# A change to a kernel

A Trainium2 kernel in raw Bass. Each change is traced through the code before it is run; then its result is given, and at the end why.

## The inputs

From the reference program:

~~~python
kernel_name = 'mk_prb_d1_jaxref_r8_4bef2e'
_drawn_inputs = setup_inputs
def setup_inputs(seed: int=0):
    np.random.seed(seed)
    _w = jnp.asarray
    def _L0_attn_setup():
        import jax, jax.numpy as jnp
        import numpy as np
        N_HEAD = 16
        HEAD_SIZE = 128
        EMBED = 128
        MULTI_HEAD_SIZE = HEAD_SIZE // N_HEAD
        B, S = (4, 256)
        key = jax.random.key(seed)
        k1, k2, k3, k4 = jax.random.split(key, 4)
        x = jax.random.normal(k1, (B, S, EMBED), dtype=jnp.float32)
        w_qkv = jax.random.normal(k2, (3 * HEAD_SIZE, EMBED), dtype=jnp.float32) * 0.02
        w_proj = jax.random.normal(k3, (EMBED, HEAD_SIZE), dtype=jnp.float32) * 0.02
        b_proj = jax.random.normal(k4, (EMBED,), dtype=jnp.float32) * 0.02
        return {'x': x, 'w_qkv': w_qkv, 'w_proj': w_proj, 'b_proj': b_proj}
    _L0_attn_in = _L0_attn_setup()
    def _L0_ffn_setup():
        import jax, jax.numpy as jnp
        import numpy as np
        D_IN, D_H, D_OUT = (128, 128, 128)
        D_MOE = 512
        N_EXPERTS = 8
        TOP_K = 2
        key = jax.random.key(seed)
        ks = jax.random.split(key, 10)
        s = lambda d: 1.0 / np.sqrt(d)
        x = jax.random.normal(ks[0], (2, 256, D_IN), dtype=jnp.float32)
        W_in = jax.random.normal(ks[1], (D_IN, D_H), dtype=jnp.float32) * s(D_IN)
        b_in = jnp.zeros((D_H,), jnp.float32)
        W_gate = jax.random.normal(ks[2], (D_H, N_EXPERTS), dtype=jnp.float32) * s(D_H)
        b_gate = jnp.zeros((N_EXPERTS,), jnp.float32)
        W1 = jax.random.normal(ks[3], (N_EXPERTS, D_H, D_MOE), dtype=jnp.float32) * s(D_H)
        b1 = jnp.zeros((N_EXPERTS, D_MOE), jnp.float32)
        W2 = jax.random.normal(ks[4], (N_EXPERTS, D_MOE, D_H), dtype=jnp.float32) * s(D_MOE)
        b2 = jnp.zeros((N_EXPERTS, D_H), jnp.float32)
        W_out = jax.random.normal(ks[5], (D_H, D_OUT), dtype=jnp.float32) * s(D_H)
        b_out = jnp.zeros((D_OUT,), jnp.float32)
        return {'x': x, 'W_in': W_in, 'b_in': b_in, 'W_gate': W_gate, 'b_gate': b_gate, 'W1': W1, 'b1': b1, 'W2': W2, 'b2': b2, 'W_out': W_out, 'b_out': b_out}
    _L0_ffn_in = _L0_ffn_setup()
    _d = {'L0_attn_x': _L0_attn_in['x'], 'L0_attn_w_qkv': _L0_attn_in['w_qkv'], 'L0_attn_w_proj': _L0_attn_in['w_proj'], 'L0_attn_b_proj': _L0_attn_in['b_proj'], 'L0_ffn_W_in': _L0_ffn_in['W_in'], 'L0_ffn_b_in': _L0_ffn_in['b_in'], 'L0_ffn_W_gate': _L0_ffn_in['W_gate'], 'L0_ffn_b_gate': _L0_ffn_in['b_gate'], 'L0_ffn_W1': _L0_ffn_in['W1'], 'L0_ffn_b1': _L0_ffn_in['b1'], 'L0_ffn_W2': _L0_ffn_in['W2'], 'L0_ffn_b2': _L0_ffn_in['b2'], 'L0_ffn_W_out': _L0_ffn_in['W_out'], 'L0_ffn_b_out': _L0_ffn_in['b_out']}
    _x0 = _d['L0_attn_x']
    _d['L0_attn_x'] = jax.random.normal(jax.random.fold_in(jax.random.key(seed), 1), (1, 2048, 128), dtype=_x0.dtype)
    del _x0
    return _d
def setup_inputs(seed=0):
    import zlib
    import numpy as np
    out = dict(_drawn_inputs(seed))
    spreads = {'L0_ffn_b_in': (0.0, 0.1),
     'L0_ffn_b_gate': (0.0, 0.1),
     'L0_ffn_b1': (0.0, 0.492),
     'L0_ffn_b2': (0.0, 0.356),
     'L0_ffn_b_out': (0.0, 0.1)}
    factors = {'L0_attn_w_qkv': 8.0, 'L0_attn_w_proj': 8.0, 'L0_attn_b_proj': 8.994}
    for name, (base, spread) in spreads.items():
        noise = np.random.default_rng([zlib.crc32(name.encode()), seed]).standard_normal(out[name].shape)
        drawn = base * np.exp(spread * noise) if base else spread * noise
        out[name] = jnp.asarray(drawn.astype(out[name].dtype))
    for name, factor in factors.items():
        out[name] = (out[name] * factor).astype(out[name].dtype)
    return out
~~~

## The kernel

This version passes the check below. Parts that the changes do not touch are left out, as marked.

~~~python
import concourse.bass as bass
from concourse import mybir
from contextlib import ExitStack
FP32 = mybir.dt.float32
FP32R = mybir.dt.float32r
I32 = mybir.dt.int32
ALU = mybir.AluOpType
ACT = mybir.ActivationFunctionType
AX = mybir.AxisListType
def attention_moe_kernel(nc, x, w_qkv, w_proj, b_proj, w_in, b_in, w_gate, b_gate,
                         w1, b1, w2, b2, w_out, b_out, out):
    P = 128
    S, D = x.shape[1], x.shape[2]
    NT = S // P
    NE, _, DM = w1.shape
    HC = DM // P
    BK = 512
    NR = S // BK
    TB = BK // P
    TOPK = 2
    SL = P
    MT = (TOPK * S + NE * (SL - 1)) // SL
    MS = MT + 1
    ER = 2 * DM + D + HC
    HW = D + NE
    HEADS = 16
    SCALE = 1.0 / float(D // HEADS) ** 0.5
    EPS = 1e-5
    LOWEST = -3.0e38
    GROUPS = [(256 * g, 256) for g in range(8)]
    PRE = 4
    WHOLE = 4
    PAIR_STEP = [[4, 5, 5, 6]] + 6 * [[1, 2, 4, 5]] + [[]]
    NG = len(GROUPS)
    SIZE = [n for _, n in GROUPS]
    CH = [BK // n for n in SIZE]
    STEPS = [NT // c for c in CH]
    FIRST = [sum(STEPS[:g]) for g in range(NG + 1)]
    TILES = [n // P for n in SIZE]
    PAIRS = [2 * t for t in TILES]
    FIRST_PAIR = [sum(PAIRS[:g]) for g in range(NG + 1)]
    ROUNDS = [t // 2 for t in TILES]
    FIRST_ROUND = [sum(ROUNDS[:g]) for g in range(NG + 1)]
    BASE_B = FIRST[PRE]
    LAST = FIRST[NG]
    PLAIN = FIRST[WHOLE]
    BY_DVE = [2, 2, 3, 3]
    NORMED = [sum(BY_DVE[:r + 1]) for r in range(NR)]
    BARE, UNTIED = 4, 2
    STAGE_AT = [20, 23, 26, 29]
    def group_of(i):
        return max(g for g in range(NG) if FIRST[g] <= i)
    def pairs_at(g, k):
        return [m for m, at in enumerate(PAIR_STEP[g]) if at == k]
    def weighed_at(s):
        return [j for j in range(NT) if 4 + (13 * (j + 1)) // 8 == s]
    BLOCK_AT = {14: 0, 22: 1, 26: 2, 31: 3}
    ctx = ExitStack()
    with ctx:
        def sb(name, shape, dt=FP32):
            return ctx.enter_context(nc.sbuf_tensor(name, shape, dt))
        def sem(name):
            return ctx.enter_context(nc.semaphore(name))
        def raw(ap):
            return ap.bitcast(FP32)
        slots_in = nc.dram_tensor("slots_in", (MT * SL, D), FP32, kind="Internal").ap()
        slots_out = nc.dram_tensor("slots_out", (MT * SL, D), FP32, kind="Internal").ap()
        x_sb = sb("x_sb", [P, NT, D])
        xn = sb("xn", [P, NT, D])
        xn_hi = sb("xn_hi", [P, NT, D], FP32R)
        xn_lo = sb("xn_lo", [P, NT, D], FP32R)
        xnT_hi = sb("xnT_hi", [P, S], FP32R)
        xnT_lo = sb("xnT_lo", [P, S], FP32R)
        hl = sb("hl", [P, NT, HW])
        q_hi = sb("q_hi", [P, 2, BK], FP32R)
        q_lo = sb("q_lo", [P, 2, BK], FP32R)
        pf = sb("pf", [P, 3, BK])
        ph = sb("ph", [P, 3, BK], FP32R)
        pl = sb("pl", [P, 3, BK], FP32R)
        ut = sb("ut", [P, BK])
        o_sb = sb("o_sb", [P, 2, 2, D])
        wtab = sb("wtab", [P, NE, ER])
        wst = sb("wst", [P, 4, ER])
        mid = sb("mid", [P, 2, HC, SL])
        xg = sb("xg", [P, 8, D])
        xgT = sb("xgT", [P, 2, SL])
        y_sb = sb("y_sb", [P, 4, D])
        cT = sb("cT", [P, BK])
        ident = sb("ident", [P, HW])
        less0 = sb("less0", [P, P])
        tri = sb("tri", [P, P])
        ones = sb("ones", [P, P])
# ... lines 93 to 116 left out
        lg = sb("lg", [P, NT, NE])
        eq = sb("eq", [P, NT, NE])
        choice = sb("choice", [P, TOPK, NT, NE])
        slot_f = sb("slot_f", [P, TOPK, NT])
        both = sb("both", [P, NT, NE])
# ... lines 122 to 124 left out
        cum = sb("cum", [P, NE, NT])
        thr = sb("thr", [P, NT])
        over = sb("over", [P, NE, NT])
        tiles_e = sb("tiles_e", [P, NE])
        tiles_c = sb("tiles_c", [P, NE])
        tiles_x = sb("tiles_x", [P, NE])
        tile_no = sb("tile_no", [P, MS])
        cmp = sb("cmp", [P, MS, NE])
        texp_f = sb("texp_f", [P, MS])
        texp = sb("texp", [P, MS], I32)
        top1 = sb("top1", [P, NT])
        top2 = sb("top2", [P, NT])
        pick = sb("pick", [P, NT])
# ... lines 138 to 145 left out
        ps = ctx.enter_context(nc.psum_tensor("ps", [P, 8, BK], FP32))
        MX, UB, MA, MB = 3, 5, 6, 7
        Z = {n: sem(n) for n in """
# ... lines 149 to 152 left out
            scattered
            q_done q_hi_ready q_lo_ready max_done max_read neg_max_ready row_done row_ready
            st_done ph_done pf_done lo_done pv_done ut_copied out_done rinv_link o_ready proj_done x_added
            staged xgT_done xgT_ready l1_done mid_act_ready mid_dve_ready y_done y_ready
            z_weighed c_ready cT_done cT_copied wo_done moe_added stored
            """.split()}
        s_x = [sem(f"x_loaded{r}") for r in range(NR)]
        s_xg = [sem(f"xg_loaded{r}") for r in range(8)]
        s_y = [sem(f"y_stored{r}") for r in range(4)]
        s_z = [sem(f"z_loaded{j}") for j in range(NT)]
        def st_bank(i):
            return i % 3 if i < BASE_B else (i - BASE_B + 2) % 3
        def keys(i):
            g = group_of(i)
            k = i - FIRST[g]
            return [CH[g] * k + h for h in range(CH[g])]
        def cols(g, h):
            return slice(SIZE[g] * h, SIZE[g] * (h + 1))
        def pair_bank(g, m):
            return 2 + 2 * (m % 2) if g == 0 else MX
        def hl_banks(r):
            b = (4, 0, 0, 2)[r]
            return ps[:, b:b + 2, 0:2 * HW].rearrange("p b (j n) -> p b j n", n=HW)
        def y_bank(t):
            return UB if t % 2 == 0 else MB
        block = ctx.enter_context(nc.Block())
        @block.sync
        def _(sp):
# ... lines 181 to 190 left out
            RZ = MT * SL // P
# ... lines 192 to 202 left out
            sp.dma_start(wtab[:, :, 2 * DM:2 * DM + D], b2.rearrange("(a e) d -> a e d", a=1).to_broadcast([P, NE, D])
                         ).then_inc(Z["tab_loaded"], 16)
            xg_src = slots_in.rearrange("(t p) d -> t p d", p=P)
            y_dst = slots_out.rearrange("(t p) d -> t p d", p=P)
            def load_xg(t):
                if t >= 8:
                    sp.wait_ge(Z["xgT_done"], t - 7)
                sp.dma_start(xg[:, t % 8, :], xg_src[t]).then_inc(s_xg[t % 8], 16)
            def store_y(t):
                sp.wait_ge(Z["y_ready"], t + 1)
                sp.dma_start(y_dst[t], y_sb[:, t % 4, :]).then_inc(s_y[t % 4], 16)
            sp.wait_ge(Z["scattered"], 16 * TOPK * NT)
            for t in range(8):
                load_xg(t)
# ... lines 217 to 228 left out
        def _(pool):
# ... lines 230 to 236 left out
            pool.tensor_copy(less0[:, :], ident[:, 0:P]).then_inc(Z["consts"], 1)
            pool.tensor_copy(wvT[:, D:D + 1], ident[:, 0:1]).then_inc(Z["consts"], 1)
# ... lines 239 to 244 left out
            pool.memset(first_tile[:, :, :], 1.0).then_inc(Z["consts"], 1)
            pool.iota(desc[:, :], pattern=[[-1, NE]], base=NE, channel_multiplier=0,
                      allow_small_or_imprecise_dtypes=True).then_inc(Z["consts"], 1)
            pool.iota(thr[:, :], pattern=[[SL, NT]], base=0, channel_multiplier=0,
                      allow_small_or_imprecise_dtypes=True).then_inc(Z["consts"], 1)
            pool.iota(tile_no[:, :], pattern=[[1, MS]], base=0, channel_multiplier=0,
                      allow_small_or_imprecise_dtypes=True).then_inc(Z["consts"], 1)
            pool.wait_ge(Z["consts"], 12)
            pool.wait_ge(Z["ones_ready"], 1)
            pool.affine_select(out=tri[:, :], in_=ones[:, :], compare_op=ALU.is_gt, fill=0.0,
                               base=0, pattern=[[1, P]], channel_multiplier=-1).then_inc(Z["consts"], 1)
# ... lines 256 to 272 left out
            def load_experts(first, n):
                _, values = nc.values_load_multi_w_load_instructions(
                    texp[0:1, first:first + n], engines=[pool.engine], min_val=0, max_val=NE - 1,
                    skip_runtime_bounds_check_because="a count of experts that is clamped to the last one")
                experts.update({first + k: v for k, v in enumerate(values)})
            def stage(t):
                if t >= 4:
                    pool.wait_ge(Z["y_ready"], t - 3)
                pool.tensor_copy(wst[:, t % 4, :], wtab[:, bass.ds(experts[t], 1), :].rearrange("p a n -> p (a n)")
                                 ).then_inc(Z["staged"], 1)
            pool.wait_ge(Z["zeroed"], 16 * 3)
            pool.wait_ge(Z["slots_ready"], 1)
            for n in range(TOPK * NT):
# ... lines 286 to 290 left out
                if n in STAGE_AT:
                    if n == STAGE_AT[0]:
                        pool.wait_ge(Z["experts_ready"], 1)
                        pool.wait_ge(Z["tab_loaded"], 16 * (2 * NE + 1))
                        pool.wait_ge(Z["wT_copied"], 5)
                        load_experts(0, 8)
                    stage(STAGE_AT.index(n))
            for t in range(4, MT):
                if t % 8 == 0:
                    load_experts(t, min(8, MS - t))
                stage(t)
            pool.wait_ge(Z["staged"], MT)
            for h in range(4):
                pool.wait_ge(s_y[h], 16 * ((MT + 3 - h) // 4))
            def weigh(j):
                pool.wait_ge(s_z[j], 32)
                pool.tensor_scalar(z[:, j, 0, :], z[:, j, 0, :], gate1[:, j:j + 1], None, ALU.mult).then_inc(Z["z_weighed"], 1)
# ... lines 308 to 317 left out
        def _(act):
# ... lines 319 to 369 left out
            def step(i):
                act.wait_ge(Z["st_done"], i + 1)
                if i >= PLAIN:
                    act.activation(ph[:, i % 3, :], ps[:, st_bank(i), :], ACT.Exp).then_inc(Z["ph_done"], 1)
                act.activation(pf[:, i % 3, :], ps[:, st_bank(i), :], ACT.Exp).then_inc(Z["pf_done"], 1)
            def copy_u(g):
                n = SIZE[g]
                act.wait_ge(Z["pv_done"], g + 1)
                if g >= 1:
                    act.wait_ge(Z["out_done"], FIRST_ROUND[g])
                act.activation(ut[:, 0:n].rearrange("e (p j) -> e j p", j=NT),
                               ps[:, UB, 0:n].rearrange("e (j p) -> e j p", j=NT), ACT.Copy).then_inc(Z["ut_copied"], 1)
# ... lines 382 to 397 left out
            def xgT_copy(t):
                act.wait_ge(Z["xgT_done"], t + 1)
                if t >= 2:
                    act.wait_ge(Z["l1_done"], 2 * (t - 1))
                act.activation(xgT[:, t % 2, :], ps[:, 4, 0:SL], ACT.Copy).then_inc(Z["xgT_ready"], 1)
            def mid_relu(t):
                act.wait_ge(Z["l1_done"], 2 * t + 1)
                if t >= 2:
                    act.wait_ge(Z["y_done"], t - 1)
                for c in range(2):
                    last = act.activation(mid[:, t % 2, c, :], ps[:, 2 * (t % 2), SL * c:SL * (c + 1)], ACT.Relu,
                                          bias=wst[:, t % 4, 2 * DM + D + c:2 * DM + D + c + 1])
                last.then_inc(Z["mid_act_ready"], 1)
            xgT_copy(0)
            copy_u(PRE - 1)
            xgT_copy(1)
            mid_relu(0)
# ... lines 415 to 418 left out
                    mid_relu(t + 1)
                else:
                    step(BASE_B)
            def cT_copy(b):
                act.wait_ge(Z["cT_done"], b + 1)
                if b >= 1:
                    act.wait_ge(Z["wo_done"], b)
                act.activation(cT[:, :], ps[:, MX, :], ACT.Copy).then_inc(Z["cT_copied"], 1)
# ... lines 427 to 437 left out
        def _(dve):
            count = {"ln": 0, "route": 0, "rinv": 0}
            def link(key, inst):
                count[key] += 1
                s = Z[key + "_link"]
                inst.then_inc(s, 1)
                dve.wait_ge(s, count[key])
# ... lines 445 to 493 left out
            def q_low(g):
                dve.wait_ge(Z["q_hi_ready"], g + 1)
                dve.tensor_tensor(q_lo[:, g % 2, 0:SIZE[g]], ps[:, MA, 0:SIZE[g]], raw(q_hi[:, g % 2, 0:SIZE[g]]),
                                  ALU.subtract).then_inc(Z["q_lo_ready"], 1)
            def pair_max(g, m):
                b = pair_bank(g, m)
                dve.wait_ge(Z["max_done"], FIRST_PAIR[g] + m + 1)
                dve.tensor_reduce(part_max[:, g % 2, m // 2, m % 2:m % 2 + 1], ps[:, b:b + 2, :], AX.XY,
                                  ALU.max).then_inc(Z["max_read"], 1)
            def row_max(g):
                dve.wait_ge(Z["max_read"], FIRST_PAIR[g + 1])
                dve.tensor_reduce(neg_max[:, g % 2, 0:TILES[g]], part_max[:, g % 2, 0:TILES[g], :], AX.X, ALU.max,
                                  negate=True).then_inc(Z["neg_max_ready"], 1)
            def low(i):
                dve.wait_ge(Z["pf_done"], i + 1)
                dve.tensor_tensor(pl[:, i % 3, :], pf[:, i % 3, :], raw(ph[:, i % 3, :]), ALU.subtract).then_inc(Z["lo_done"], 1)
# ... lines 510 to 518 left out
            def add_out(g):
                first = GROUPS[g][0] // P
                at = x_sb[:, first:first + TILES[g], :]
                dve.wait_ge(Z["proj_done"], FIRST_ROUND[g + 1])
                dve.wait_ge(Z["x_biased"], 1 + first + TILES[g])
                return dve.tensor_tensor(at, ps[:, MB, 0:SIZE[g]].rearrange("p (j e) -> p j e", e=D), at, ALU.add)
# ... lines 525 to 527 left out
            def pick_first(c):
                link("route", dve.tensor_tensor(eq[every], eq[every], desc[:, :].unsqueeze(1).to_broadcast([P, NT, NE]), ALU.mult))
                link("route", dve.tensor_reduce(pick[:, :], eq[every], AX.X, ALU.max))
                return dve.tensor_tensor(choice[:, c, :, :], eq[every], bc_e(pick), ALU.is_equal)
            def route_first():
                dve.wait_ge(Z["hl_ready"], NR)
                dve.wait_ge(Z["b1_loaded"], 16 * 2)
                link("route", dve.tensor_tensor(lg[every], hl[:, :, D:HW], bg_sb[:, :].unsqueeze(1).to_broadcast([P, NT, NE]), ALU.add))
                link("route", dve.tensor_reduce(top1[:, :], lg[every], AX.X, ALU.max))
                link("route", dve.tensor_tensor(eq[every], lg[every], bc_e(top1), ALU.is_equal))
                link("route", pick_first(0))
            def route_second():
                link("route", dve.scalar_tensor_tensor(out=lg[every], in0=choice[:, 0, :, :], scalar=LOWEST, in1=lg[every],
                                                       op0=ALU.mult, op1=ALU.add))
                link("route", dve.tensor_reduce(top2[:, :], lg[every], AX.X, ALU.max))
                link("route", dve.tensor_tensor(eq[every], lg[every], bc_e(top2), ALU.is_equal))
                dve.tensor_tensor(gap[:, :], top2[:, :], top1[:, :], ALU.subtract).then_inc(Z["gap_ready"], 1)
                link("route", pick_first(1))
                dve.tensor_tensor(both[every], choice[:, 0, :, :], choice[:, 1, :, :], ALU.add).then_inc(Z["both_ready"], 1)
            def route_slots():
                dve.wait_ge(Z["prefix_done"], 1)
                below, total = [ps[:, MB, P * k:P * (k + 1)].rearrange("p (j e) -> p j e", e=NE) for k in (1, 2)]
                flat = "p e j -> p (e j)"
                link("route", dve.tensor_copy(tot[every], total.rearrange("p j e -> p e j")))
                link("route", dve.tensor_tensor_scan(cum[every].rearrange(flat), first_tile[every].rearrange(flat),
                                                     tot[every].rearrange(flat), 0.0, ALU.mult, ALU.add))
                link("route", dve.tensor_tensor(over[every], cum[:, :, NT - 1:NT].to_broadcast([P, NE, NT]),
                                                thr[:, :].unsqueeze(1).to_broadcast([P, NE, NT]), ALU.is_gt))
                dve.tensor_tensor(cum[every], cum[every], tot[every], ALU.subtract)
                link("route", dve.tensor_reduce(tiles_e[:, :], over[every], AX.X, ALU.add))
                link("route", dve.tensor_tensor_scan(tiles_c[:, :], ones[:, 0:NE], tiles_e[:, :], 0.0, ALU.mult, ALU.add))
                link("route", dve.tensor_tensor(tiles_x[:, :], tiles_c[:, :], tiles_e[:, :], ALU.subtract))
                link("route", dve.scalar_tensor_tensor(out=cum[every], in0=tiles_x[:, :].unsqueeze(2).to_broadcast([P, NE, NT]),
                                                       scalar=float(SL), in1=cum[every], op0=ALU.mult, op1=ALU.add))
                dve.tensor_tensor(lg[every], below, cum[every].rearrange("p e j -> p j e"), ALU.add).then_inc(Z["prefix_read"], 1)
                dve.wait_ge(Z["prefix_read"], 1)
                link("route", dve.tensor_tensor(choice[:, :, :, :], choice[:, :, :, :],
                                                lg[every].unsqueeze(1).to_broadcast([P, TOPK, NT, NE]), ALU.mult))
                link("route", dve.tensor_reduce(slot_f[:, :, :], choice[:, :, :, :], AX.X, ALU.add))
                dve.tensor_copy(slots[:, :, :], slot_f[:, :, :]).then_inc(Z["slots_ready"], 1)
            def route_experts():
                link("route", dve.tensor_tensor(cmp[every], tile_no[:, :].unsqueeze(2).to_broadcast([P, MS, NE]),
                                                tiles_c[:, :].unsqueeze(1).to_broadcast([P, MS, NE]), ALU.is_ge))
                link("route", dve.tensor_reduce(texp_f[:, :], cmp[every], AX.X, ALU.add))
                dve.tensor_scalar(texp[:, :], texp_f[:, :], float(NE - 1), None, ALU.min).then_inc(Z["experts_ready"], 1)
            def route_gates():
                dve.wait_ge(Z["e2_ready"], 1)
                link("route", dve.tensor_scalar(den[:, :], e2[:, :], 1.0, None, ALU.add))
                link("route", dve.reciprocal(gate1[:, :], den[:, :]))
                dve.tensor_tensor(gate2[:, :], e2[:, :], gate1[:, :], ALU.mult).then_inc(Z["gates_ready"], 1)
            q_low(0)
            for m in range(PAIRS[0]):
                pair_max(0, m)
            row_max(0)
            dve.wait_ge(Z["consts"], 14)
            route_first()
            route_second()
            def tail(g, k):
                if k in (2, 4) and (k - 2) // 2 < ROUNDS[g - 1]:
                    scale_out(g - 1, (k - 2) // 2)
                if k == 1 + 2 * ROUNDS[g - 1]:
                    add_out(g - 1).then_inc(Z["x_added"], 1)
            for g in range(PRE):
                for k in range(STEPS[g]):
                    for m in pairs_at(g, k):
                        pair_max(g + 1, m)
                    if k == PAIR_STEP[g][-1]:
                        row_max(g + 1)
                    if FIRST[g] + k >= PLAIN:
                        low(FIRST[g] + k)
                    if k == 0:
                        q_low(g + 1)
                    if g > 0:
                        tail(g, k)
                    if g == 0 and k == 3:
                        route_slots()
                    if g == 1 and k == 0:
                        route_experts()
                    if g == 1 and k == 1:
                        route_gates()
            def mid_relu(t):
                dve.wait_ge(Z["l1_done"], 2 * t + 2)
                if t >= 2:
                    dve.wait_ge(Z["y_done"], t - 1)
                for c in range(2, HC):
                    last = dve.tensor_scalar(mid[:, t % 2, c, :], ps[:, 2 * (t % 2) + 1, SL * (c - 2):SL * (c - 1)],
                                             wst[:, t % 4, 2 * DM + D + c:2 * DM + D + c + 1], 0.0, ALU.add, ALU.max)
                last.then_inc(Z["mid_dve_ready"], 1)
            def y_add(t):
                dve.wait_ge(Z["y_done"], t + 1)
                if t >= 4:
                    dve.wait_ge(s_y[t % 4], 16 * (t // 4))
                dve.tensor_tensor(y_sb[:, t % 4, :], ps[:, y_bank(t), 0:D], wst[:, t % 4, 2 * DM:2 * DM + D],
                                  ALU.add).then_inc(Z["y_ready"], 1)
            mid_relu(0)
            for t in range(MT):
                if t + 1 < MT:
# ... lines 625 to 664 left out
        def _(pe):
# ... lines 666 to 768 left out
            def values(i):
                g = group_of(i)
                first, final = i == FIRST[g], i == FIRST[g + 1] - 1
                dst = ps[:, UB, 0:SIZE[g]]
                if first and g == PRE:
                    pe.wait_ge(Z["y_ready"], MT)
                elif first and g > 0:
                    pe.wait_ge(Z["ut_copied"], g)
                if g < WHOLE:
                    pe.wait_ge(Z["pf_done"], i + 1)
                    for h, c in enumerate(keys(i)):
                        last = pe.matmul(dst, xn[:, c, :], pf[:, i % 3, cols(g, h)], start=(first and h == 0),
                                         stop=(final and h == CH[g] - 1))
                    if final:
                        last.then_inc(Z["pv_done"], 1)
                    return
                pe.wait_ge(Z["ph_done"], i - PLAIN + 1)
                if g == WHOLE:
                    pe.wait_ge(Z["xnn_lo_ready"], keys(i)[-1] // TB + 1)
                for h, c in enumerate(keys(i)):
                    pe.matmul(dst, xn_hi[:, c, :], ph[:, i % 3, cols(g, h)], start=(first and h == 0), stop=False)
                    pe.matmul(dst, xn_lo[:, c, :], ph[:, i % 3, cols(g, h)], start=False, stop=False)
                pe.wait_ge(Z["lo_done"], i - PLAIN + 1)
                for h, c in enumerate(keys(i)):
                    last = pe.matmul(dst, xn_hi[:, c, :], pl[:, i % 3, cols(g, h)], start=False,
                                     stop=(final and h == CH[g] - 1))
                if final:
                    last.then_inc(Z["pv_done"], 1)
# ... lines 797 to 809 left out
            def project(g, r):
                n = FIRST_ROUND[g] + r
                pe.wait_ge(Z["o_ready"], n + 1)
                if r == 0:
                    pe.wait_ge(Z["x_added"], g)
                    if g == 0:
                        pe.wait_ge(Z["prefix_read"], 1)
                    if g == PRE:
                        pe.wait_ge(Z["y_ready"], MT)
                for k in range(2):
                    at = P * (2 * r + k)
                    last = pe.matmul(ps[:, MB, at:at + P], o_sb[:, n % 2, k, :], wpT[:, :], start=True, stop=True)
                last.then_inc(Z["proj_done"], 1)
# ... lines 823 to 868 left out
            def xg_transpose(t):
                pe.wait_ge(s_xg[t % 8], 16 * (t // 8 + 1))
                if t == 0:
                    pe.wait_ge(Z["max_read"], FIRST_PAIR[PRE + 1])
                else:
                    pe.wait_ge(Z["xgT_ready"], t)
                pe.transpose(ps[:, 4, 0:SL], xg[:, t % 8, :], ident[:, 0:P]).then_inc(Z["xgT_done"], 1)
            def layer1(t):
                pe.wait_ge(Z["staged"], t + 1)
                pe.wait_ge(Z["xgT_ready"], t + 1)
                if t < 2:
                    pe.wait_ge(Z["pf_done"], BASE_B)
                else:
                    pe.wait_ge(Z["mid_act_ready"], t - 1)
                    pe.wait_ge(Z["mid_dve_ready"], t - 1)
                for h in range(2):
                    for c in (2 * h, 2 * h + 1):
                        last = pe.matmul(ps[:, 2 * (t % 2) + h, SL * (c % 2):SL * (c % 2 + 1)],
                                         wst[:, t % 4, P * c:P * (c + 1)], xgT[:, t % 2, :], start=True, stop=True)
                    last.then_inc(Z["l1_done"], 1)
            def layer2(t):
                pe.wait_ge(Z["mid_act_ready"], t + 1)
                pe.wait_ge(Z["mid_dve_ready"], t + 1)
                if t == 0:
                    pe.wait_ge(Z["ut_copied"], PRE)
                elif t == 1:
                    pe.wait_ge(Z["x_added"], PRE)
                else:
                    pe.wait_ge(Z["y_ready"], t - 1)
                for c in range(HC):
                    last = pe.matmul(ps[:, y_bank(t), 0:D], mid[:, t % 2, c, :], wst[:, t % 4, DM + D * c:DM + D * (c + 1)],
                                     start=(c == 0), stop=(c == HC - 1))
                last.then_inc(Z["y_done"], 1)
            xg_transpose(0)
            values(BASE_B - 2)
            xg_transpose(1)
            values(BASE_B - 1)
            layer1(0)
            for t in range(MT):
# ... lines 908 to 918 left out
                if t == 1:
                    for r in range(ROUNDS[PRE - 1]):
                        project(PRE - 1, r)
                layer2(t)
            def moe_transpose(b, pairs):
                pe.wait_ge(Z["c_ready"], TB * (b + 1))
                pe.wait_ge(Z["max_read"], pairs)
                for j in range(TB):
                    last = pe.transpose(ps[:, MX, P * j:P * (j + 1)], z[:, TB * b + j, 0, :], ident[:, 0:P])
                last.then_inc(Z["cT_done"], 1)
# ... lines 929 to 962 left out
_INS = ['L0_attn_x', 'L0_attn_w_qkv', 'L0_attn_w_proj', 'L0_attn_b_proj', 'L0_ffn_W_in', 'L0_ffn_b_in',
        'L0_ffn_W_gate', 'L0_ffn_b_gate', 'L0_ffn_W1', 'L0_ffn_b1', 'L0_ffn_W2', 'L0_ffn_b2', 'L0_ffn_W_out',
        'L0_ffn_b_out']
_OUTS = [((1, 2048, 128), 'float32')]
def kernel(**inputs):
# ... lines 968 to 973 left out
    for name in _INS:
        a = _np.ascontiguousarray(inputs[name])
        arrays[f"in_{name}_dram"] = a
        args.append(nc.dram_tensor(f"in_{name}_dram", a.shape, _mybir.dt.from_np(a.dtype), kind="ExternalInput").ap())
    for i, (shape, dtype) in enumerate(_OUTS):
        dt = _mybir.dt.from_np(_np.dtype(dtype))
        args.append(nc.dram_tensor(f"out_{i}_dram", shape, dt, kind="ExternalOutput").ap())
# ... lines 981 to 984 left out
~~~

## The check

Each version is built for the chip and then run in the instruction-level simulator with its race detector on. The run must end, and the outputs must be finite and agree with the reference within bounds. A version can fail by a data race, a semaphore race, a deadlock, NaN or inf, wrong values, a read of memory that it has not written, or a refusal by the build. The simulator fills memory that was never written with NaN and refuses most reads of bytes that still belong to an earlier tile.

## Change 1, to the kernel above

~~~diff
--- before.py
+++ after.py
@@ -19,8 +19,21 @@
     TB = BK // P
     TOPK = 2
     SL = P
-    MT = (TOPK * S + NE * (SL - 1)) // SL
-    MS = MT + 1
+    HU = SL // 2
+    NF = TOPK * S // SL
+    NU = (TOPK * S + NE * (HU - 1)) // HU - 2 * NF
+    ND = (NU + 1) // 2
+    MT = NF + ND
+    MS = NF + 2 * ND
+    DOUBLE_AT = [8, 16, 24, 32]
+    ORDER = []
+    for _t in range(MT):
+        ORDER.append(NF + DOUBLE_AT.index(_t) if _t in DOUBLE_AT else _t - sum(d < _t for d in DOUBLE_AT))
+    HALVES = [0 if n < NF else min(2, NU - 2 * (n - NF)) for n in ORDER]
+    RING = 6
+    ENTRY = [sum(max(1, HALVES[q]) for q in range(_t)) for _t in range(MT + 1)]
+    TILE_OF = [max(_t for _t in range(MT) if ENTRY[_t] <= n) for n in range(ENTRY[MT])]
+    NW = ENTRY[MT]
     ER = 2 * DM + D + HC
     HW = D + NE
     HEADS = 16
@@ -30,7 +43,7 @@
     GROUPS = [(256 * g, 256) for g in range(8)]
     PRE = 4
     WHOLE = 4
-    PAIR_STEP = [[4, 5, 5, 6]] + 6 * [[1, 2, 4, 5]] + [[]]
+    PAIR_STEP = [[2, 4, 5, 6]] + 6 * [[1, 2, 4, 5]] + [[]]
     NG = len(GROUPS)
     SIZE = [n for _, n in GROUPS]
     CH = [BK // n for n in SIZE]
@@ -72,15 +85,15 @@
         xnT_hi = sb("xnT_hi", [P, S], FP32R)
         xnT_lo = sb("xnT_lo", [P, S], FP32R)
         hl = sb("hl", [P, NT, HW])
-        q_hi = sb("q_hi", [P, 2, BK], FP32R)
-        q_lo = sb("q_lo", [P, 2, BK], FP32R)
+        q_hi = sb("q_hi", [P, 2, max(SIZE)], FP32R)
+        q_lo = sb("q_lo", [P, 2, max(SIZE)], FP32R)
         pf = sb("pf", [P, 3, BK])
         ph = sb("ph", [P, 3, BK], FP32R)
         pl = sb("pl", [P, 3, BK], FP32R)
         ut = sb("ut", [P, BK])
         o_sb = sb("o_sb", [P, 2, 2, D])
         wtab = sb("wtab", [P, NE, ER])
-        wst = sb("wst", [P, 4, ER])
+        wst = sb("wst", [P, RING, ER])
         mid = sb("mid", [P, 2, HC, SL])
         xg = sb("xg", [P, 8, D])
         xgT = sb("xgT", [P, 2, SL])
@@ -128,9 +141,17 @@
         tiles_e = sb("tiles_e", [P, NE])
         tiles_c = sb("tiles_c", [P, NE])
         tiles_x = sb("tiles_x", [P, NE])
+        left_e = sb("left_e", [P, NE])
+        halves_e = sb("halves_e", [P, NE])
+        halves_c = sb("halves_c", [P, NE])
+        full_end = sb("full_end", [P, NE])
+        shift = sb("shift", [P, NE])
         tile_no = sb("tile_no", [P, MS])
+        half_no = sb("half_no", [P, MS])
         cmp = sb("cmp", [P, MS, NE])
         texp_f = sb("texp_f", [P, MS])
+        texp_h = sb("texp_h", [P, MS])
+        texp_b = sb("texp_b", [P, MS])
         texp = sb("texp", [P, MS], I32)
         top1 = sb("top1", [P, NT])
         top2 = sb("top2", [P, NT])
@@ -153,7 +174,7 @@
             scattered
             q_done q_hi_ready q_lo_ready max_done max_read neg_max_ready row_done row_ready
             st_done ph_done pf_done lo_done pv_done ut_copied out_done rinv_link o_ready proj_done x_added
-            staged xgT_done xgT_ready l1_done mid_act_ready mid_dve_ready y_done y_ready
+            staged xgT_done xgT_ready l1_done mid_act_ready mid_dve_ready yT_done yT_copied y_done y_ready
             z_weighed c_ready cT_done cT_copied wo_done moe_added stored
             """.split()}
         s_x = [sem(f"x_loaded{r}") for r in range(NR)]
@@ -173,6 +194,13 @@
         def hl_banks(r):
             b = (4, 0, 0, 2)[r]
             return ps[:, b:b + 2, 0:2 * HW].rearrange("p b (j n) -> p b j n", n=HW)
+        def parts(t):
+            if HALVES[t] == 0:
+                return [(ENTRY[t], 0, slice(0, SL))]
+            return [(ENTRY[t] + h, HU * h, slice(HU * h, HU * (h + 1))) for h in range(HALVES[t])]
+        def yT_at(t):
+            d = ORDER[t] - NF
+            return cT[:, SL * d:SL * d + HU * HALVES[t]]
         def y_bank(t):
             return UB if t % 2 == 0 else MB
         block = ctx.enter_context(nc.Block())
@@ -207,10 +235,11 @@
             def load_xg(t):
                 if t >= 8:
                     sp.wait_ge(Z["xgT_done"], t - 7)
-                sp.dma_start(xg[:, t % 8, :], xg_src[t]).then_inc(s_xg[t % 8], 16)
+                sp.dma_start(xg[:, t % 8, :], xg_src[ORDER[t]]).then_inc(s_xg[t % 8], 16)
             def store_y(t):
                 sp.wait_ge(Z["y_ready"], t + 1)
-                sp.dma_start(y_dst[t], y_sb[:, t % 4, :]).then_inc(s_y[t % 4], 16)
+                n = HU if HALVES[t] == 1 else SL
+                sp.dma_start(y_dst[ORDER[t], 0:n, :], y_sb[0:n, t % 4, :]).then_inc(s_y[t % 4], 16)
             sp.wait_ge(Z["scattered"], 16 * TOPK * NT)
             for t in range(8):
                 load_xg(t)
@@ -245,11 +274,16 @@
             pool.memset(first_tile[:, :, :], 1.0).then_inc(Z["consts"], 1)
             pool.iota(desc[:, :], pattern=[[-1, NE]], base=NE, channel_multiplier=0,
                       allow_small_or_imprecise_dtypes=True).then_inc(Z["consts"], 1)
-            pool.iota(thr[:, :], pattern=[[SL, NT]], base=0, channel_multiplier=0,
+            pool.iota(thr[:, :], pattern=[[SL, NT]], base=HU, channel_multiplier=0,
                       allow_small_or_imprecise_dtypes=True).then_inc(Z["consts"], 1)
-            pool.iota(tile_no[:, :], pattern=[[1, MS]], base=0, channel_multiplier=0,
+            pool.iota(tile_no[:, 0:NF], pattern=[[1, NF]], base=0, channel_multiplier=0,
                       allow_small_or_imprecise_dtypes=True).then_inc(Z["consts"], 1)
-            pool.wait_ge(Z["consts"], 12)
+            pool.iota(tile_no[:, NF:MS].rearrange("p (d h) -> p d h", h=2), pattern=[[1, ND], [0, 2]], base=NF, channel_multiplier=0,
+                      allow_small_or_imprecise_dtypes=True).then_inc(Z["consts"], 1)
+            pool.memset(half_no[:, 0:NF], float(NE)).then_inc(Z["consts"], 1)
+            pool.iota(half_no[:, NF:MS], pattern=[[-1, 2 * ND]], base=NU - 1, channel_multiplier=0,
+                      allow_small_or_imprecise_dtypes=True).then_inc(Z["consts"], 1)
+            pool.wait_ge(Z["consts"], 15)
             pool.wait_ge(Z["ones_ready"], 1)
             pool.affine_select(out=tri[:, :], in_=ones[:, :], compare_op=ALU.is_gt, fill=0.0,
                                base=0, pattern=[[1, P]], channel_multiplier=-1).then_inc(Z["consts"], 1)
@@ -275,10 +309,17 @@
                     texp[0:1, first:first + n], engines=[pool.engine], min_val=0, max_val=NE - 1,
                     skip_runtime_bounds_check_because="a count of experts that is clamped to the last one")
                 experts.update({first + k: v for k, v in enumerate(values)})
-            def stage(t):
-                if t >= 4:
-                    pool.wait_ge(Z["y_ready"], t - 3)
-                pool.tensor_copy(wst[:, t % 4, :], wtab[:, bass.ds(experts[t], 1), :].rearrange("p a n -> p (a n)")
+            def stage(n):
+                t = TILE_OF[n]
+                at = ORDER[t] if HALVES[t] == 0 else NF + 2 * (ORDER[t] - NF) + n - ENTRY[t]
+                if n == ENTRY[t]:
+                    if HALVES[t]:
+                        load_experts(at, HALVES[t])
+                    elif ORDER[t] % 8 == 0:
+                        load_experts(at, 8)
+                if n >= RING:
+                    pool.wait_ge(Z["y_ready"], TILE_OF[n - RING] + 1)
+                pool.tensor_copy(wst[:, n % RING, :], wtab[:, bass.ds(experts[at], 1), :].rearrange("p a n -> p (a n)")
                                  ).then_inc(Z["staged"], 1)
             pool.wait_ge(Z["zeroed"], 16 * 3)
             pool.wait_ge(Z["slots_ready"], 1)
@@ -293,13 +334,10 @@
                         pool.wait_ge(Z["experts_ready"], 1)
                         pool.wait_ge(Z["tab_loaded"], 16 * (2 * NE + 1))
                         pool.wait_ge(Z["wT_copied"], 5)
-                        load_experts(0, 8)
                     stage(STAGE_AT.index(n))
-            for t in range(4, MT):
-                if t % 8 == 0:
-                    load_experts(t, min(8, MS - t))
-                stage(t)
-            pool.wait_ge(Z["staged"], MT)
+            for n in range(len(STAGE_AT), NW):
+                stage(n)
+            pool.wait_ge(Z["staged"], NW)
             for h in range(4):
                 pool.wait_ge(s_y[h], 16 * ((MT + 3 - h) // 4))
             def weigh(j):
@@ -404,10 +442,14 @@
                 act.wait_ge(Z["l1_done"], 2 * t + 1)
                 if t >= 2:
                     act.wait_ge(Z["y_done"], t - 1)
-                for c in range(2):
-                    last = act.activation(mid[:, t % 2, c, :], ps[:, 2 * (t % 2), SL * c:SL * (c + 1)], ACT.Relu,
-                                          bias=wst[:, t % 4, 2 * DM + D + c:2 * DM + D + c + 1])
+                for n, w, rows in parts(t):
+                    for c in range(2):
+                        last = act.activation(mid[:, t % 2, c, rows], ps[:, 2 * (t % 2), SL * c + w:SL * c + w + rows.stop - rows.start],
+                                              ACT.Relu, bias=wst[:, n % RING, 2 * DM + D + c:2 * DM + D + c + 1])
                 last.then_inc(Z["mid_act_ready"], 1)
+            def yT_copy(t):
+                act.wait_ge(Z["yT_done"], 1 + ORDER[t] - NF)
+                act.activation(yT_at(t), ps[:, MA, 0:HU * HALVES[t]], ACT.Copy).then_inc(Z["yT_copied"], 1)
             xgT_copy(0)
             copy_u(PRE - 1)
             xgT_copy(1)
@@ -419,6 +461,8 @@
                     mid_relu(t + 1)
                 else:
                     step(BASE_B)
+                if HALVES[t]:
+                    yT_copy(t)
             def cT_copy(b):
                 act.wait_ge(Z["cT_done"], b + 1)
                 if b >= 1:
@@ -544,31 +588,54 @@
                 dve.tensor_tensor(gap[:, :], top2[:, :], top1[:, :], ALU.subtract).then_inc(Z["gap_ready"], 1)
                 link("route", pick_first(1))
                 dve.tensor_tensor(both[every], choice[:, 0, :, :], choice[:, 1, :, :], ALU.add).then_inc(Z["both_ready"], 1)
-            def route_slots():
+            def below():
+                return ps[:, MB, P:2 * P].rearrange("p (j e) -> p j e", e=NE)
+            def route_slots_a():
                 dve.wait_ge(Z["prefix_done"], 1)
-                below, total = [ps[:, MB, P * k:P * (k + 1)].rearrange("p (j e) -> p j e", e=NE) for k in (1, 2)]
+                total = ps[:, MB, 2 * P:3 * P].rearrange("p (j e) -> p j e", e=NE)
                 flat = "p e j -> p (e j)"
                 link("route", dve.tensor_copy(tot[every], total.rearrange("p j e -> p e j")))
                 link("route", dve.tensor_tensor_scan(cum[every].rearrange(flat), first_tile[every].rearrange(flat),
                                                      tot[every].rearrange(flat), 0.0, ALU.mult, ALU.add))
                 link("route", dve.tensor_tensor(over[every], cum[:, :, NT - 1:NT].to_broadcast([P, NE, NT]),
                                                 thr[:, :].unsqueeze(1).to_broadcast([P, NE, NT]), ALU.is_gt))
+                link("route", dve.tensor_reduce(tiles_e[:, :], over[every], AX.X, ALU.add))
+                link("route", dve.scalar_tensor_tensor(out=left_e[:, :], in0=tiles_e[:, :], scalar=-float(SL),
+                                                       in1=cum[:, :, NT - 1], op0=ALU.mult, op1=ALU.add))
                 dve.tensor_tensor(cum[every], cum[every], tot[every], ALU.subtract)
-                link("route", dve.tensor_reduce(tiles_e[:, :], over[every], AX.X, ALU.add))
-                link("route", dve.tensor_tensor_scan(tiles_c[:, :], ones[:, 0:NE], tiles_e[:, :], 0.0, ALU.mult, ALU.add))
-                link("route", dve.tensor_tensor(tiles_x[:, :], tiles_c[:, :], tiles_e[:, :], ALU.subtract))
+                dve.tensor_tensor_scan(tiles_c[:, :], ones[:, 0:NE], tiles_e[:, :], 0.0, ALU.mult, ALU.add)
+                link("route", dve.tensor_scalar(halves_e[:, :], left_e[:, :], 0.0, None, ALU.is_gt))
+                dve.tensor_tensor(tiles_x[:, :], tiles_c[:, :], tiles_e[:, :], ALU.subtract)
+                dve.tensor_scalar(full_end[:, :], tiles_c[:, :], float(SL), None, ALU.mult)
+                link("route", dve.tensor_tensor_scan(halves_c[:, :], ones[:, 0:NE], halves_e[:, :], 0.0, ALU.mult, ALU.add))
                 link("route", dve.scalar_tensor_tensor(out=cum[every], in0=tiles_x[:, :].unsqueeze(2).to_broadcast([P, NE, NT]),
                                                        scalar=float(SL), in1=cum[every], op0=ALU.mult, op1=ALU.add))
-                dve.tensor_tensor(lg[every], below, cum[every].rearrange("p e j -> p j e"), ALU.add).then_inc(Z["prefix_read"], 1)
+            def route_slots_b():
+                link("route", dve.tensor_tensor(shift[:, :], halves_c[:, :], halves_e[:, :], ALU.subtract))
+                link("route", dve.scalar_tensor_tensor(out=shift[:, :], in0=shift[:, :], scalar=-float(HU), in1=full_end[:, :],
+                                                       op0=ALU.mult, op1=ALU.subtract))
+                link("route", dve.tensor_scalar(shift[:, :], shift[:, :], float(HU * (2 * NF + NU - 1)), None, ALU.add))
+                dve.tensor_tensor(lg[every], below(), cum[every].rearrange("p e j -> p j e"), ALU.add).then_inc(Z["prefix_read"], 1)
                 dve.wait_ge(Z["prefix_read"], 1)
+                link("route", dve.tensor_tensor(eq[every], lg[every], full_end[:, :].unsqueeze(1).to_broadcast([P, NT, NE]), ALU.is_ge))
+                link("route", dve.tensor_tensor(eq[every], eq[every], shift[:, :].unsqueeze(1).to_broadcast([P, NT, NE]), ALU.mult))
+                link("route", dve.tensor_tensor(lg[every], lg[every], eq[every], ALU.add))
+            def route_slots_c():
                 link("route", dve.tensor_tensor(choice[:, :, :, :], choice[:, :, :, :],
                                                 lg[every].unsqueeze(1).to_broadcast([P, TOPK, NT, NE]), ALU.mult))
                 link("route", dve.tensor_reduce(slot_f[:, :, :], choice[:, :, :, :], AX.X, ALU.add))
                 dve.tensor_copy(slots[:, :, :], slot_f[:, :, :]).then_inc(Z["slots_ready"], 1)
             def route_experts():
-                link("route", dve.tensor_tensor(cmp[every], tile_no[:, :].unsqueeze(2).to_broadcast([P, MS, NE]),
-                                                tiles_c[:, :].unsqueeze(1).to_broadcast([P, MS, NE]), ALU.is_ge))
-                link("route", dve.tensor_reduce(texp_f[:, :], cmp[every], AX.X, ALU.add))
+                def no_less(t, of, out):
+                    link("route", dve.tensor_tensor(cmp[every], t[:, :].unsqueeze(2).to_broadcast([P, MS, NE]),
+                                                    of[:, :].unsqueeze(1).to_broadcast([P, MS, NE]), ALU.is_ge))
+                    link("route", dve.tensor_reduce(out[:, :], cmp[every], AX.X, ALU.add))
+                no_less(tile_no, tiles_c, texp_f)
+                no_less(half_no, halves_c, texp_h)
+                link("route", dve.tensor_tensor(texp_h[:, :], texp_h[:, :], texp_f[:, :], ALU.subtract))
+                link("route", dve.tensor_scalar(texp_b[:, :], texp_f[:, :], float(NE), None, ALU.is_ge))
+                link("route", dve.tensor_tensor(texp_h[:, :], texp_h[:, :], texp_b[:, :], ALU.mult))
+                link("route", dve.tensor_tensor(texp_f[:, :], texp_f[:, :], texp_h[:, :], ALU.add))
                 dve.tensor_scalar(texp[:, :], texp_f[:, :], float(NE - 1), None, ALU.min).then_inc(Z["experts_ready"], 1)
             def route_gates():
                 dve.wait_ge(Z["e2_ready"], 1)
@@ -579,7 +646,7 @@
             for m in range(PAIRS[0]):
                 pair_max(0, m)
             row_max(0)
-            dve.wait_ge(Z["consts"], 14)
+            dve.wait_ge(Z["consts"], 17)
             route_first()
             route_second()
             def tail(g, k):
@@ -589,18 +656,22 @@
                     add_out(g - 1).then_inc(Z["x_added"], 1)
             for g in range(PRE):
                 for k in range(STEPS[g]):
+                    if g == 0 and k == 3:
+                        route_slots_a()
                     for m in pairs_at(g, k):
                         pair_max(g + 1, m)
+                        if g == 0 and m == 1:
+                            route_slots_b()
                     if k == PAIR_STEP[g][-1]:
                         row_max(g + 1)
+                        if g == 0:
+                            route_slots_c()
                     if FIRST[g] + k >= PLAIN:
                         low(FIRST[g] + k)
                     if k == 0:
                         q_low(g + 1)
                     if g > 0:
                         tail(g, k)
-                    if g == 0 and k == 3:
-                        route_slots()
                     if g == 1 and k == 0:
                         route_experts()
                     if g == 1 and k == 1:
@@ -609,16 +680,20 @@
                 dve.wait_ge(Z["l1_done"], 2 * t + 2)
                 if t >= 2:
                     dve.wait_ge(Z["y_done"], t - 1)
-                for c in range(2, HC):
-                    last = dve.tensor_scalar(mid[:, t % 2, c, :], ps[:, 2 * (t % 2) + 1, SL * (c - 2):SL * (c - 1)],
-                                             wst[:, t % 4, 2 * DM + D + c:2 * DM + D + c + 1], 0.0, ALU.add, ALU.max)
+                for n, w, rows in parts(t):
+                    for c in range(2, HC):
+                        at = SL * (c - 2) + w
+                        last = dve.tensor_scalar(mid[:, t % 2, c, rows], ps[:, 2 * (t % 2) + 1, at:at + rows.stop - rows.start],
+                                                 wst[:, n % RING, 2 * DM + D + c:2 * DM + D + c + 1], 0.0, ALU.add, ALU.max)
                 last.then_inc(Z["mid_dve_ready"], 1)
             def y_add(t):
                 dve.wait_ge(Z["y_done"], t + 1)
                 if t >= 4:
                     dve.wait_ge(s_y[t % 4], 16 * (t // 4))
-                dve.tensor_tensor(y_sb[:, t % 4, :], ps[:, y_bank(t), 0:D], wst[:, t % 4, 2 * DM:2 * DM + D],
-                                  ALU.add).then_inc(Z["y_ready"], 1)
+                for n, _, rows in parts(t):
+                    last = dve.tensor_tensor(y_sb[rows, t % 4, :], ps[rows, y_bank(t), 0:D], wst[rows, n % RING, 2 * DM:2 * DM + D],
+                                             ALU.add)
+                last.then_inc(Z["y_ready"], 1)
             mid_relu(0)
             for t in range(MT):
                 if t + 1 < MT:
@@ -874,7 +949,7 @@
                     pe.wait_ge(Z["xgT_ready"], t)
                 pe.transpose(ps[:, 4, 0:SL], xg[:, t % 8, :], ident[:, 0:P]).then_inc(Z["xgT_done"], 1)
             def layer1(t):
-                pe.wait_ge(Z["staged"], t + 1)
+                pe.wait_ge(Z["staged"], ENTRY[t + 1])
                 pe.wait_ge(Z["xgT_ready"], t + 1)
                 if t < 2:
                     pe.wait_ge(Z["pf_done"], BASE_B)
@@ -882,9 +957,11 @@
                     pe.wait_ge(Z["mid_act_ready"], t - 1)
                     pe.wait_ge(Z["mid_dve_ready"], t - 1)
                 for h in range(2):
-                    for c in (2 * h, 2 * h + 1):
-                        last = pe.matmul(ps[:, 2 * (t % 2) + h, SL * (c % 2):SL * (c % 2 + 1)],
-                                         wst[:, t % 4, P * c:P * (c + 1)], xgT[:, t % 2, :], start=True, stop=True)
+                    for n, w, rows in parts(t):
+                        for c in (2 * h, 2 * h + 1):
+                            at = SL * (c % 2) + w
+                            last = pe.matmul(ps[:, 2 * (t % 2) + h, at:at + rows.stop - rows.start],
+                                             wst[:, n % RING, P * c:P * (c + 1)], xgT[:, t % 2, rows], start=True, stop=True)
                     last.then_inc(Z["l1_done"], 1)
             def layer2(t):
                 pe.wait_ge(Z["mid_act_ready"], t + 1)
@@ -896,9 +973,23 @@
                 else:
                     pe.wait_ge(Z["y_ready"], t - 1)
                 for c in range(HC):
-                    last = pe.matmul(ps[:, y_bank(t), 0:D], mid[:, t % 2, c, :], wst[:, t % 4, DM + D * c:DM + D * (c + 1)],
+                    last = pe.matmul(ps[:, y_bank(t), 0:D], mid[:, t % 2, c, :], wst[:, ENTRY[t] % RING, DM + D * c:DM + D * (c + 1)],
                                      start=(c == 0), stop=(c == HC - 1))
                 last.then_inc(Z["y_done"], 1)
+            def layer2_halves(t):
+                pe.wait_ge(Z["mid_act_ready"], t + 1)
+                pe.wait_ge(Z["mid_dve_ready"], t + 1)
+                if ORDER[t] == NF:
+                    pe.wait_ge(Z["o_ready"], FIRST_ROUND[PRE])
+                for n, _, rows in parts(t):
+                    for c in range(HC):
+                        last = pe.matmul(ps[:, MA, rows], wst[:, n % RING, DM + D * c:DM + D * (c + 1)], mid[:, t % 2, c, rows],
+                                         start=(c == 0), stop=(c == HC - 1))
+                last.then_inc(Z["yT_done"], 1)
+            def turn_halves(t):
+                pe.wait_ge(Z["yT_copied"], 1 + ORDER[t] - NF)
+                pe.wait_ge(Z["y_ready"], t - 1)
+                pe.transpose(ps[0:HU * HALVES[t], y_bank(t), 0:D], yT_at(t), ident[:, 0:P]).then_inc(Z["y_done"], 1)
             xg_transpose(0)
             values(BASE_B - 2)
             xg_transpose(1)
@@ -919,7 +1010,12 @@
                 if t == 1:
                     for r in range(ROUNDS[PRE - 1]):
                         project(PRE - 1, r)
-                layer2(t)
+                if t >= 1 and HALVES[t - 1]:
+                    turn_halves(t - 1)
+                if HALVES[t]:
+                    layer2_halves(t)
+                else:
+                    layer2(t)
             def moe_transpose(b, pairs):
                 pe.wait_ge(Z["c_ready"], TB * (b + 1))
                 pe.wait_ge(Z["max_read"], pairs)
~~~

### Trace

1. Hunks in order.
- Constants: `HU, NF, NU, ND, MT, MS, DOUBLE_AT, ORDER, HALVES, RING, ENTRY, TILE_OF, NW`, and `PAIR_STEP[0]`.
- SBUF: `q_hi`/`q_lo` narrower, `wst` 4 to 6 slots, eight small tiles. New semaphores `yT_done` and `yT_copied`; helpers `parts`, `yT_at`.
- SP: loads and stores permuted by `ORDER`; a single half stores 64 rows.
- Pool: `thr` base, two-part `tile_no`, `half_no`, `consts` 15; `stage(n)` by entry.
- ACT: `mid_relu` by parts; `yT_copy` from bank MA to `cT`.
- DVE: routing in three parts, half slots, new expert numbers, `consts` 17; relu and `y_add` by parts.
- PE: `layer1` by parts, `layer2_halves` into MA, `turn_halves` into UB, one trip late.

2. Numbers. NF = 4096/128 = 32. NU = 4600//64 - 64 = 7, ND = 4, MT = 36, MS = 40. `ORDER` gives t=8→32, 16→33, 24→34, 32→35; t=9→8 and t=35→31, a permutation of 0..35. `HALVES` is 2,2,2,1 at those four. `ENTRY[8]`=8, `ENTRY[9]`=10, `ENTRY[36]`=39 = NW.

3. Can the slots overflow? `thr` = 64+128j, so c in (64,192] gives one full tile and c in (128,192] also a half. Each expert uses ceil(c/64) units, and the sum is at most 4600//64 = 71. Full tiles fill upward from unit 0; half i sits at unit 70-i. With 2F+H ≤ 71 they never meet. At c=2048, j=15 gives 1984 < 2048, so 16 tiles and no half. The top row is 4543, inside 36·128 = 4608.

4. Eight halves are possible, and only seven units lie at or past 64. The eighth lands at unit 63, inside tile 31. Which expert does tile 31 get? F ≤ 31 there, so `texp_f` = 8 for tile 31. `half_no` = 8 makes `texp_h` = 8; the result 8 is clamped to 7. The eighth half, with all experts having one, is expert 7's. Correct.

5. More than 32 full tiles: `tile_no` 32,32,33,33,... gives `texp_f` < 8, `texp_b` = 0, so both halves take the full tile's expert. Otherwise `texp_b` = 1 and the sum is `texp_h`. For entry 38 (the single half), `half_no` = 0, which is unit 70. Entry index in `stage`: 32+2·3+0 = 38. Agreement.

6. Slot arithmetic: `shift` = -64·(halves before) - `full_end` + 64·70. Rows with `lg >= full_end` gain it, giving offset in the half plus 64·(70-i). Unchosen rows are multiplied by a zero in `choice`.

7. DVE read-after-write. The Trainium skill (VectorE: DVE Perf Modes) warns that the drain alone does not protect it. `left_e` is linked before `halves_e`. The unlinked `cum` subtract and `tiles_c` scan come before the linked `halves_e`; VectorE is FIFO, so its wait covers them before `tiles_x` and `full_end` read `tiles_c`. Those two come before the linked `halves_c`, which covers `tiles_x` for the `cum` update. `shift` is linked three times; `lg` is guarded by `prefix_read`; `eq` and `lg` updates are linked. `cmp` is reused only after a linked reduce.

8. `below` is now read at k=4, later than `total`. Can PE overwrite MB between? `project(0, r)` has `pe.wait_ge(Z["prefix_read"], 1)`, incremented by that read. No other printed writer intervenes.

9. `pair_max(1,0)` moves to k=2, ahead of `route_slots_a`. It needs q of group 1; `q_low(1)` is at k=0 and later groups pair at k=1. `step_pair`, `pair` and `prefix` are left out. In the printed lines `both_ready` precedes the loop, so no cycle appears.

10. `consts`: three Pool increments added before the wait, 12→15, and the later two give 17. DVE waits 17. `tile_no` and `half_no` are written in full: 0:32 and 32:40 each.

11. Staging. Loads: t=0,9,18,27 load 8; t=8,16,24,32 load 2,2,2,1, 39 values against 40 before. At t=17, `ORDER` 15 still uses the value loaded at t=9, under its own key. `stage(6)` waits `y_ready` ≥ 1; `stage(14)` replaces entry 8, part of tile 8, and waits ≥ 9; `stage(38)` replaces entry 32, tile 29, and waits ≥ 30. `y_ready` follows every reader of that tile's weights. `TILE_OF` closes slot reuse.

12. Does the late turn deadlock? The PE and ACT loop heads are partly left out; the visible tails show work for t+1 before t. PE trip 8: `layer1(9)`, `layer2_halves(8)`. ACT: `mid_relu(9)` needs `y_done` 8, from trip 7; then `yT_copy(8)`. PE trip 9: `layer1(10)` needs `staged` 12, so `stage(11)` needs `y_ready` 6; and mid semaphores 9, given a trip earlier. `turn_halves(8)` needs `yT_copied` 1 and `y_ready` 7, then raises `y_done` to 9. Only then does `mid_relu(10)` need 9. `layer2(9)` needs `y_ready` 8, from tile 7. The last, t=32, turns in trip 33 < 36.

13. Half math. `matmul(ps[:, MA, rows], W2 chunk, mid)` gives y transposed, [128,64]; the second group clears bits over the bank, but the first group is finished and its data stays. ACT copies 128 (or 64) columns. The transpose of [128,64] writes ps[0:64, UB, 0:128]. `y_add` for the second half starts all operands at partition 64, one quadrant, legal for VectorE with one PSUM input.

14. Bank MA. First use waits `o_ready` ≥ 4, the scaled outputs of group 3. Later uses follow PE's own wait on `yT_copied`. `scale_out`, `out_rows` and `q_high` are left out, so these MA users are not visible. Bank UB at t=8: `y_ready` ≥ 7 covers `y_add(6)`.

15. `cT`: four disjoint ranges 128d. `cT_copy(0)` waits `cT_done`, raised by a PE transpose later than every turn; the skill's TensorE page says matmuls complete in program order. Closed.

16. `mid[:,0]` at t=10 is rewritten after `y_done` 9, which follows `layer2_halves(8)` on PE. Closed by the same order.

17. Stores: each s_y gets 9 stores, matching (39-h)//4 = 9. Rows 4544..4607 of `slots_out` stay unwritten, and no slot number reaches them. Zeroing of `slots_in` scales with `RZ` = 36 in unprinted lines, and the printed wait still expects three DMAs.

18. Space: +9248 (`wst`) +640 (small tiles) -4096 (q) = +5792 bytes per partition. Part of the allocations is left out, so no total can be formed; the printed ones sum to about 165 KB before the change, out of about 213 KB usable.

19. Forecast: no fault followed from a printed line. The riskiest new access is the deferred use of MA and UB, closed by `pe.wait_ge(Z["yT_copied"], ...)` and `pe.wait_ge(Z["y_ready"], t - 1)`. The remaining risk is in unprinted bank users around the earlier pair and in space. A pass is expected.

Verdict before the run: it passes the check (chance of passing: 82 in 100).

### Result

The version failed with a data race.

~~~text
PsumBankConflict: PSUM bank conflict (core 0): Activation READ(ps) and the earlier PE WRITE(ps) both use PSUM bank 2, partitions 0-31, and nothing orders them: the earlier instruction is PE instruction #795 and engine Activation is only synchronized with PE instructions through #783.
Prior Instruction I-3447 :  PE Matmult out=[dt.float32@ps_set+1280:[[4096, 128], [1, 256]]] in=[dt.float32r@q_lo_set:[[512, 128], [1, 256]], dt.float32r@xnT_hi_set+128:[[2048, 128], [1, 128]]] start_tensor_calc=False stop_tensor_calc=True tile_size=(128, 128) tile_position=(0, 0)  update:S[st_done]++1
Current Instruction I-1325 : ACT Activation wait:S[y_done]>=34 out=[dt.float32@mid_set+512:[[1024, 128], [1, 128]]] in=[dt.float32@ps_set+1024:[[4096, 128], [1, 128]], dt.float32@wst_set+3464:[[6936, 128], [1, 1]], 1, 0] func=ActivationFunctionType.Relu 
~~~

## Trying a fix

The current instruction waits `y_done` >= 34 and reads `ps_set+1024` (bank 2) and `wst_set+3464`, which is slot 2, entry 38: `mid_relu(35)` on ACT. The prior one, PE #795, is a score matmul at `ps_set+1280`, also bank 2, raising `st_done`. `st_bank(BASE_B)` is 2, and ACT replaces the next tile's relu by `step(BASE_B)` on its last trip, so PE likely issues those scores in trip 35, before `layer2(35)` waits for the relus. The old `MT` was 39: tile 38 used banks 0 and 1, leaving bank 2 free. The change's `MT` = 36 ends on odd tile 35, in banks 2 and 3. The last tile can again use 0 and 1. Counting parity from the end in `layer1` and both `mid_relu` does so, leaving the later score banks alone.

~~~diff
--- before.py
+++ after.py
@@ -202,4 +202,6 @@
             d = ORDER[t] - NF
             return cT[:, SL * d:SL * d + HU * HALVES[t]]
+        def l1_bank(t):
+            return 2 * ((MT - 1 - t) % 2)
         def y_bank(t):
             return UB if t % 2 == 0 else MB
@@ -445,5 +447,5 @@
                 for n, w, rows in parts(t):
                     for c in range(2):
-                        last = act.activation(mid[:, t % 2, c, rows], ps[:, 2 * (t % 2), SL * c + w:SL * c + w + rows.stop - rows.start],
+                        last = act.activation(mid[:, t % 2, c, rows], ps[:, l1_bank(t), SL * c + w:SL * c + w + rows.stop - rows.start],
                                               ACT.Relu, bias=wst[:, n % RING, 2 * DM + D + c:2 * DM + D + c + 1])
                 last.then_inc(Z["mid_act_ready"], 1)
@@ -684,5 +686,5 @@
                     for c in range(2, HC):
                         at = SL * (c - 2) + w
-                        last = dve.tensor_scalar(mid[:, t % 2, c, rows], ps[:, 2 * (t % 2) + 1, at:at + rows.stop - rows.start],
+                        last = dve.tensor_scalar(mid[:, t % 2, c, rows], ps[:, l1_bank(t) + 1, at:at + rows.stop - rows.start],
                                                  wst[:, n % RING, 2 * DM + D + c:2 * DM + D + c + 1], 0.0, ALU.add, ALU.max)
                 last.then_inc(Z["mid_dve_ready"], 1)
@@ -961,5 +963,5 @@
                         for c in (2 * h, 2 * h + 1):
                             at = SL * (c % 2) + w
-                            last = pe.matmul(ps[:, 2 * (t % 2) + h, at:at + rows.stop - rows.start],
+                            last = pe.matmul(ps[:, l1_bank(t) + h, at:at + rows.stop - rows.start],
                                              wst[:, n % RING, P * c:P * (c + 1)], xgT[:, t % 2, rows], start=True, stop=True)
                     last.then_inc(Z["l1_done"], 1)
~~~

Tile 35 moves to banks 0 and 1. Tile 34 holds banks 2 and 3, and `layer2(34)` waits for its relus before trip 35. Tile 0 now starts in 2 and 3: `pf_done` >= `BASE_B` covers the scores, and the `max_read` wait in `xg_transpose(0)` covers bank 3. No count or space changes. A left-out user of bank 2 or 3 near tile 0, or a later hidden fault, is the remaining risk; a pass is likely. Chance of passing: 88 in 100.

The patched version passed the check.

The pass confirms that the last tile and the scores of `BASE_B` no longer share a bank without order; which trip issues those scores stays a guess at left-out lines, and the patched version was not run on a chip. The patch cures the fault by placement: no wait is added, and no overlap or part of the change is given up. `st_bank` is another place where the banks could be kept apart.

## Why change 1 failed

The deciding rule is from the Trainium skill's PSUM page: two engines on one bank and quadrant must be ordered, whichever columns they use. Before the change, bank 2 last belonged to tile 37, and PE awaited its relus in `layer2(37)`, a trip before the last. A chip could be harmed: a collision error, or a relu of scores (not run).

The trace in hindsight. No step visited `return i % 3 if i < BASE_B else (i - BASE_B + 2) % 3`. Step 2 computed `MT` = 36 but never set it beside the old value, (4096 + 1016)//128 = 39, so the parity flip went unseen.

Step 12 holds as far as it goes, but stops short. It followed the last double tile, t=32, to its turn in trip 33, and not the last trip. The printed ACT code runs `mid_relu(35)` on trip 34, then `step(BASE_B)` on trip 35, and both banks were computable. `layer2`'s `pe.wait_ge(Z["mid_act_ready"], t + 1)` is the first printed PE wait for that relu.

Step 19 is the false one. It called the deferred use of MA and UB the riskiest access, placed the remaining risk in space and in unprinted bank users around the earlier pair, and expected a pass; the fault was in bank 2, which the last expert tile came to share with the scores of `BASE_B`, and the step did not name it. What step 14 says of MA and UB is not contradicted by the runs.

To carry over. When a change alters the trip count of a loop whose banks rotate with the trip number, recompute the banks of the last trips and compare them with every bank that the next phase touches before it waits for the accesses of those trips.
